# A change to a kernel

A Trainium2 kernel in raw Bass. Each change is traced through the code before it is run; then its result is given, and at the end why.

## The inputs

From the reference program:

~~~python
kernel_name = 'mk_gnn_ffn_d4_gnn_r64_41c606'
~~~

The reference program's inputs, by name, type and shape:

~~~text
x: float32 [128, 512]
src: int32 [2048]
dst: int32 [2048]
edge_weight: float32 [2048]
L0_gnn_emb_1: float32 [512, 128]
L0_gnn_emb_2: float32 [512, 128]
L0_gnn_alpha_p: float32 [1]
L0_gnn_beta_p: float32 [1]
L0_ffn_Wg: float32 [512, 8]
L0_ffn_W1: float32 [8, 512, 1024]
L0_ffn_b1: float32 [8, 1024]
L0_ffn_W2: float32 [8, 1024, 512]
L0_ffn_b2: float32 [8, 512]
L1_gnn_eps: float32 []
L1_gnn_W1: float32 [512, 512]
L1_gnn_b1: float32 [512]
L1_gnn_W2: float32 [512, 512]
L1_gnn_b2: float32 [512]
L1_gnn_gamma: float32 [512]
L1_gnn_beta: float32 [512]
L1_ffn_Wr: float32 [512, 8]
L1_ffn_br: float32 [8]
L1_ffn_W1: float32 [8, 512, 32]
L1_ffn_b1: float32 [8, 32]
L1_ffn_W2: float32 [8, 32, 512]
L1_ffn_b2: float32 [8, 512]
L2_gnn_gate_W: float32 [512, 4]
L2_gnn_gate_b: float32 [4]
L2_gnn_Wl: float32 [4, 2, 512, 512]
L2_gnn_bl: float32 [4, 2, 512]
L2_gnn_Wr: float32 [4, 2, 512, 512]
L2_ffn_rw: float32 [7, 512]
L2_ffn_rb: float32 [7]
L2_ffn_w1: float32 [8, 512, 2048]
L2_ffn_b1: float32 [8, 2048]
L2_ffn_w2: float32 [8, 2048, 512]
L2_ffn_b2: float32 [8, 512]
L3_gnn_Wq: float32 [512, 512]
L3_gnn_Wk: float32 [512, 512]
L3_gnn_Wv: float32 [512, 512]
L3_gnn_Wo: float32 [512, 512]
L3_gnn_ln1_g: float32 [512]
L3_gnn_ln1_b: float32 [512]
L3_gnn_ln2_g: float32 [512]
L3_gnn_ln2_b: float32 [512]
L3_gnn_W1: float32 [512, 32]
L3_gnn_b1: float32 [32]
L3_gnn_W2: float32 [32, 512]
L3_gnn_b2: float32 [512]
L3_ffn_gate_w: float32 [8, 512]
L3_ffn_w1: float32 [8, 1024, 512]
L3_ffn_w2: float32 [8, 512, 1024]
L3_ffn_sg_gate: float32 [1024, 512]
L3_ffn_sg_up: float32 [1024, 512]
L3_ffn_sg_down: float32 [512, 1024]
~~~

## The kernel

This version passes the check below. Parts that the changes do not touch are left out, as marked.

~~~python
from contextlib import ExitStack
import concourse.bass as bass
from concourse import mybir
P = 128
D = 512
KC = D // P
NE = 2048
EC = NE // P
RAW_SLOTS = 8
SPLIT_SLOTS = 4
BRIDGE = {"l0g": 0, "l0f": 4, "l1f": 37, "l2g": 23, "l2f": 30, "l3g": 28, "l3f": 40}
SIM_AT = 12
FIRST_HOTS = 2
EARLY_COUNTS = 4
AHEAD = 2
# ... lines 16 to 18 left out
DK = D // HEADS
# ... lines 20 to 32 left out
G_L3G = G_L2F + 64
G_L3F = G_L3G + 4
CHUNKS = G_L3F + 38
class Pipe:
    def __init__(self, tag, g0, n, per_expert, turned, summed, act, lead=0, selected=None):
        self.tag, self.g0, self.n, self.U = tag, g0, n, per_expert
        self.turned = turned
        self.summed = summed
        self.act, self.lead = act, lead
        self.route = lead or 1
        self.selected = selected
    def chunk(self, s):
        if self.lead:
            return self.g0 + 2 * s if s <= self.n else self.g0 + 2 * self.n + (s - self.n)
        if s < 2:
            return self.g0 + s
        return self.g0 + 2 * (s - 1) if s <= self.n else self.g0 + 2 * self.n - 1
    def loops(self):
        return (self.n - 4) // 4
L0F = Pipe("l0f", G_L0F, 16, 2, 0, 1, ACT.Gelu_apprx_tanh, selected=0)
# ... lines 53 to 78 stand in the diff
STAGES = {
    "var": NORMED, "rstd": NORMED,
    "xn": LAYERS, "xt": LAYERS,
# ... lines 82 to 89 left out
def nth(stage, tag):
    return STAGES[stage].index(tag) + 1
def agg_slot(e):
    return 0 if e == 2 else 1
def at(count, per, it):
    return count if it is None else count + per * it
def gnn_ffn_kernel(nc, A, out):
    with ExitStack() as ctx:
# ... lines 98 to 102 left out
        def sm(name):
            if name not in named:
                named[name] = ctx.enter_context(nc.semaphore("s_" + name))
            return named[name]
        raw = sb("raw", [P, RAW_SLOTS, KC, D])
        w_hi = sb("w_hi", [P, SPLIT_SLOTS, KC, D], F32R)
        w_lo = sb("w_lo", [P, SPLIT_SLOTS, KC, D], F32R)
        X = sb("X", [P, D])
        XN = sb("XN", [P, D])
        XT = sb("XT", [P, KC, P])
        x_hi = sb("x_hi", [P, KC, P], F32R)
        x_lo = sb("x_lo", [P, KC, P], F32R)
# ... lines 115 to 117 left out
        aggT_hi = sb("aggT_hi", [P, 2, KC, P], F32R)
        aggT_lo = sb("aggT_lo", [P, 2, KC, P], F32R)
        bias_hl = sb("bias_hl", [P, BL_COL + D], F32R)
        scratch = sb("scratch", [P, 4 * D])
        affine = sb("affine", [P, 4, D])
# ... lines 123 to 129 left out
        ident = sb("ident", [P, P])
# ... lines 131 to 155 left out
        mv = sb("mv", [P, 2])
        rstd = sb("rstd", [P, 2])
        mhalf = sb("mhalf", [P, 1])
        half = sb("half", [16, 2])
        src_hot = raw[:, RAW_SLOTS - 2].rearrange("p c n -> p (c n)").rearrange("p (k n) -> p k n", n=P)
        dst_hot = raw[:, RAW_SLOTS - 1].rearrange("p c n -> p (c n)").rearrange("p (k n) -> p k n", n=P)
        weight_hot = affine[:].rearrange("p c n -> p (c n)").rearrange("p (k n) -> p k n", n=P)
        sel_raw = h[:].rearrange("p b n -> p (b n)")
# ... lines 164 to 170 stand in the diff
        wt = [bank("wt0"), bank("wt1")]
        ms = bank("ms")
        landed = [sm(f"landed{i}") for i in range(RAW_SLOTS)]
        w_hi_ready = sm("w_hi_ready")
        blocked_hi = sm("blocked_hi")
        w_lo_ready = sm("w_lo_ready")
        blocked_lo = sm("blocked_lo")
        w_blocked = sm("w_blocked")
        w_turned = sm("w_turned")
        chunk_done = sm("chunk_done")
        h_ready = sm("h_ready")
# ... lines 182 to 187 left out
        def wait_rounded(engine, g, quarters=4, it=None):
            before, per_loop = rounded(g)
            engine.wait_ge(blocked_hi if blocked(g) else w_hi_ready, at(4 * before + quarters, 4 * per_loop, it))
        def wait_split(engine, g, quarters=4, it=None):
            before, per_loop = rounded(g)
            engine.wait_ge(blocked_lo if blocked(g) else w_lo_ready, at(4 * before + quarters, 4 * per_loop, it))
        block = ctx.enter_context(nc.Block())
        def w1_unit(w, U, u, it):
            wv = w.rearrange("e (c p) n -> e p c n", p=P)
            return wv[at(u // U, 4 // U, it)][:, :, (u % U) * D:(u % U + 1) * D]
# ... lines 198 to 208 stand in the diff
                sp.dma_start(ends_i[:, n], A[name].rearrange("(p k) -> p k", p=P)).then_inc(sm("edges_in"), 16)
            sp.dma_start(ends[:, 2], A["edge_weight"].rearrange("(p k) -> p k", p=P)).then_inc(sm("edges_in"), 16)
            def small(dst, src, sem):
                sp.dma_start(dst, src).then_inc(sm(sem), 16)
            def early_loads(g):
# ... lines 214 to 223 left out
                if g == RAW_SLOTS - 2:
                    sp.wait_ge(sm("hot_used"), EC)
                    sp.wait_ge(sm("counted"), EC)
# ... lines 227 to 240 left out
                if g == RAW_SLOTS + 2:
                    sp.wait_ge(sm("l0g_x12"), 1)
                    for c in range(KC):
                        small(side[:, c].rearrange("p (e n) -> p e n", n=H1),
                              A["L1_ffn_W1"][:, c * P:(c + 1) * P, :].rearrange("e p n -> p e n"), "l1f_w1")
            def load(g, source, it=None):
# ... lines 247 to 282 stand in the diff
                with sp.Fori(0, pipe.loops() - (peeled - 4) // 4) as it:
                    for s in range(peeled, peeled + 4):
                        step(s, it)
                for s in range(4 + 4 * pipe.loops(), pipe.n + 2):
                    step(s)
# ... lines 288 to 292 left out
            for s in range(E4 + 2):
                for e, layer in ((s, 0), (s - 2, 1)):
                    if 0 <= e < E4:
                        load(g, square(A["L2_gnn_Wr"][e, layer]))
                        load(g + 1, square(A["L2_gnn_Wl"][e, layer]))
                        g += 2
            steps(L2F, lambda u, it: w1_unit(A["L2_ffn_w1"], 4, u, it),
# ... lines 300 to 307 stand in the diff
        @block.gpsimd
        def _(pool):
# ... lines 310 to 320 left out
            def inv_std(tag):
                pool.wait_ge(sm("var"), nth("var", tag))
                link(pool.tensor_scalar(rstd[:, 0:1], mv[:, 1:2], LN_EPS, None, ALU.add))
                pool.tensor_tensor(rstd[:, 1:2], rstd[:, 0:1], mhalf[:], ALU.pow).then_inc(sm("rstd"), 1)
# ... lines 325 to 336 left out
            link(pool.memset(half[:], 1.0))
            link(pool.affine_select(out=half[:, 0:1], in_=half[:, 0:1], compare_op=ALU.is_gt, fill=0.0, base=-7,
# ... lines 339 to 358 stand in the diff
        @block.scalar
        def _(act):
            def small(dst, src, sem):
                act.dma_start(dst, src).then_inc(sm(sem), 16)
            small(X[:], A["x"], "x_in")
# ... lines 364 to 366 left out
            for i, name in enumerate(("L0_gnn_alpha_p", "L0_gnn_beta_p", "L1_gnn_eps")):
                small(scal[:, i:i + 1], A[name].partition_broadcast(P), "scal_in")
            def round_block(g, q, it=None):
# ... lines 370 to 389 stand in the diff
            def round_x(tag, plain):
                act.wait_ge(sm("xt"), nth("xt", tag))
                act.activation(x_hi[:], tp[:].rearrange("p (c n) -> p c n", n=P), ACT.Copy).then_inc(sm("xhi"), 1)
                if plain:
                    act.wait_ge(sm("xlo"), nth("xlo", tag))
                    act.activation(XT[:], tp[:].rearrange("p (c n) -> p c n", n=P), ACT.Copy).then_inc(
                        sm("xt32"), 1)
            def round_turned(ready, bank_ap, dst, done):
                act.wait_ge(sm(ready), 1)
                act.activation(dst, bank_ap[:].rearrange("p (c n) -> p c n", n=P), ACT.Copy).then_inc(sm(done), 1)
            def pipeline(pipe, after0):
                def select(q, it=None):
# ... lines 402 to 404 left out
                    act.activation(sel[:, q % 2], src.bitcast(F32), ACT.Copy).then_inc(sel_ready, 1)
                def step(s, it=None):
                    g = pipe.chunk(s)
                    if pipe.selected is not None and s % 2 == 0 and s < pipe.n and (s >= 4 or s == 0):
# ... lines 409 to 417 stand in the diff
                            g += 1
# ... lines 419 to 445 stand in the diff
                    for s in range(4, 8):
                        step(s, it)
                for s in range(4 + 4 * pipe.loops(), pipe.n + 2):
                    step(s)
            def exp_logits(tag, E):
                act.wait_ge(sm("max"), nth("max", tag))
                act.activation(row[:, 1, 0:E], row[:, 0, 0:E], ACT.Exp, bias=row[:, 7, 0:1],
                               accum_out=row[:, 7, 1:2]).then_inc(sm("exp"), 1)
            def halve_bias(cols, raw_cols):
                act.activation(bias_hl[0:16, cols], scratch[0:16, raw_cols], ACT.Copy).then_inc(sm("bias_hi"), 1)
# ... lines 456 to 461 left out
            act.activation(sel_all[:].rearrange("p e n -> p (e n)"), sel_raw, ACT.Copy).then_inc(sm("sel_all"), 1)
# ... lines 463 to 466 left out
            act.wait_ge(sm("xt"), nth("xt", "l0g"))
            act.activation(XT[:], tp[:].rearrange("p (c n) -> p c n", n=P), ACT.Copy).then_inc(sm("xt32"), 1)
# ... lines 469 to 472 left out
            act.activation(h[:, 0, 0:2 * P], pre[0][:, 0:2 * P], ACT.Copy).then_inc(sm("l0g_x12s"), 1)
            act.wait_ge(sm("max"), nth("max", "l0g"))
# ... lines 475 to 519 left out
            for s in range(E4 + 2):
# ... lines 521 to 537 left out
                if s >= 2:
# ... lines 539 to 541 left out
                    act.wait_ge(chunk_done, g + 2)
# ... lines 543 to 559 left out
            act.wait_ge(chunk_done, G_L3G + 1)
            act.activation(h[:, 0], pre[0][:], ACT.Copy).then_inc(sm("l3g_q"), 1)
            act.wait_ge(chunk_done, G_L3G + 2)
            act.activation(h[:, 1], pre[1][:], ACT.Copy).then_inc(sm("l3g_k"), 1)
            act.wait_ge(sm("l3g_qT"), 1)
            act.activation(scratch[:, 2 * D:3 * D], tp[:], ACT.Copy).then_inc(sm("l3g_qTs"), 1)
            def turned_pair(g, first):
                if first == 0:
                    act.wait_ge(chunk_done, g - SPLIT_SLOTS + 1)
                for q in (first, first + 1):
                    round_turned_quarter(g, q)
            def exp_half(p):
# ... lines 572 to 614 stand in the diff
                passes = [(xs_hi, hi, k) for k in range(KC)] + [(xs_hi, lo, k) for k in range(KC)] + [
                    (xs_lo, hi, k) for k in range(KC)]
                wait_rounded(pe, g, 4, it)
                for i, (xs, ws, k) in enumerate(passes):
                    if i % 3 == 0 and turned_within(g) is not None:
                        turn_weights(turned_within(g), i // 3, it)
                    if i == KC:
                        wait_split(pe, g, 4, it)
                    if i == 2 * KC and low is not None:
                        pe.wait_ge(low[0], low[1])
                    last = pe.matmul(dst, xs[:, k], ws[:, k], start=start and i == 0,
                                     stop=stop and i == len(passes) - 1 and bias is None)
                if bias is not None:
                    pair, rows, halves = bias
                    if g in (G_L0F, G_L2F):
                        pe.wait_ge(*((sm("l0_bias"), 1) if g == G_L0F else (sm("l2_bias"), 4)))
                    pe.wait_ge(sel_ready, pair)
                    last = pe.matmul(dst, rows, halves, start=False, stop=True)
                last.then_inc(chunk_done, 1)
            def turn(dst, src, done, n=KC):
                for c in range(n):
                    last = pe.transpose(dst[:, c * P:(c + 1) * P], src[:, c * P:(c + 1) * P], ident[:])
                last.then_inc(done, 1)
            def keep_clock(n):
                for _ in range(n):
                    pe.transpose(ms[:, 0:P], ident[:], ident[:])
            def turn_x(tag):
# ... lines 642 to 650 stand in the diff
                    last = pe.matmul(ms[:, 0:E], XT[:, c], w[:, c, 0:E], start=c == 0, stop=c == KC - 1)
                last.then_inc(sm("logits"), 1)
            def turn_gates(tag, n):
                pe.wait_ge(sm("gates"), nth("gates", tag))
                pe.transpose(ms[0:n, 0:P], gates[:, 0:n], ident[:]).then_inc(sm("gT"), 1)
            def seed(tag, dst):
                pe.wait_ge(sm("gTs"), nth("gTs", tag))
                return pe.matmul(dst, gT[:], b2[0:E8, :], start=True, stop=tag != "l1f")
            def pipeline(pipe, router, seeded, between=None):
                def step(s, it=None):
                    g = pipe.chunk(s)
                    low = None
                    if s == 0:
                        pe.wait_ge(sm("xhi"), nth("xhi", pipe.tag))
# ... lines 665 to 674 stand in the diff
                            col = (s % pipe.U) * D
                            bias = (at(pipe.selected + s // 2 + 1, 2, it), sel[:, (s // 2) % 2],
                                    bias_hl[:, col:col + D])
                        product(g, pre[s % 2][:], x_hi, x_lo, True, True, it, bias, low)
# ... lines 679 to 683 left out
                    if 1 <= s <= pipe.n:
                        if s - 1 < pipe.lead:
                            pe.wait_ge(sm("shared_ready"), s)
                        else:
                            pe.wait_ge(h_ready, at(pipe.turned + s - pipe.lead, 4, it))
                        if pipe.turned + s - 1 > 0:
                            pe.wait_ge(hT_lo_ready, at(pipe.turned + s - 1, 4, it))
                        turn(tp, h[:, (s - 1) % 2], h_turned)
                    if s >= 2:
                        pe.wait_ge(hT_hi_ready, at(pipe.turned + s - 1, 4, it))
                        if s % 2 == 0 and s >= 4:
                            pe.wait_ge(y_summed, at(pipe.summed + (s - 4) // 2, 2, it))
# ... lines 696 to 808 left out
            for s in range(E4 + 2):
# ... lines 810 to 829 left out
                if s >= 2:
# ... lines 831 to 835 left out
                    product(g, y[s % 2][:], hT_hi[:, s % 2], hT_lo[:, s % 2], False, False,
                            low=(sm("l2g_h_lo"), s - 1))
                    pe.wait_ge(sm("l2g_agg_hi"), s - 1)
                    product(g + 1, y[s % 2][:], aggT_hi[:, agg_slot(s - 2)], aggT_lo[:, agg_slot(s - 2)], False, True,
                            low=(sm("l2g_agg_lo"), s - 1))
# ... lines 841 to 845 left out
            pe.wait_ge(sm("xhi"), nth("xhi", "l3g"))
            product(G_L3G, pre[0][:], x_hi, x_lo, True, True, low=(sm("xlo"), nth("xlo", "l3g")))
            product(G_L3G + 1, pre[1][:], x_hi, x_lo, True, True)
            pe.wait_ge(sm("l3g_q"), 1)
# ... lines 850 to 857 stand in the diff
                for p in range(2):
                    rows = slice(p * DK, (p + 1) * DK)
                    last = pe.matmul(pre[p][:, j * P:(j + 1) * P], scratch[rows, 2 * D + j * P:2 * D + (j + 1) * P],
                                     scratch[rows, 3 * D + j * P:3 * D + (j + 1) * P], start=True, stop=True)
# ... lines 862 to 870 left out
            def weigh_values(p):
                pe.wait_ge(sm("l3g_pTs"), p + 1)
                for j in range(HEADS // 2):
                    i, hd = 4 * p + j, 2 * j + p
                    last = pe.matmul(pre[p][:, j * (DK + 1):(j + 1) * (DK + 1)], probs_T[:, i * P:(i + 1) * P],
# ... lines 876 to 883 stand in the diff
            weigh_values(0)
            weigh_values(1)
# ... lines 886 to 907 stand in the diff
        def _(dve):
# ... lines 909 to 915 left out
            def statistics(tag, src):
                link(dve.bn_stats(st[:], src))
                dve.bn_aggr(mv[:], st[:]).then_inc(sm("var"), 1)
            def centre_scale(tag, dst, src, gamma):
                dve.wait_ge(sm("var"), nth("var", tag))
# ... lines 921 to 928 left out
            def normalise_x(tag):
                dve.wait_ge(sm("rstd"), nth("rstd", tag))
                dve.tensor_scalar(XN[:], X[:], mv[:, 0:1], rstd[:, 1:2], ALU.subtract, ALU.mult).then_inc(sm("xn"), 1)
            def low_x(tag):
                dve.wait_ge(sm("xhi"), nth("xhi", tag))
                dve.tensor_tensor(x_lo[:], chunks4(tp), x_hi[:].bitcast(F32), ALU.subtract).then_inc(
                    sm("xlo"), 1)
            def low_turned(ready, bank_ap, hi, dst, done):
                dve.wait_ge(sm(ready), 1)
                dve.tensor_tensor(dst, chunks4(bank_ap), hi.bitcast(F32), ALU.subtract).then_inc(sm(done), 1)
            def split_quarter(g, q):
                wait_rounded(dve, g)
# ... lines 941 to 969 stand in the diff
                                      ALU.subtract).then_inc(w_lo_ready, 4)
            def top(values, E, k, src, dst):
# ... lines 972 to 981 left out
            def logits_in(tag, E, bias=None):
                dve.wait_ge(sm("logits"), nth("logits", tag))
# ... lines 984 to 987 left out
            def negative_max(tag, E):
                link(dve.reduce_max(row[:, 7, 2:3], row[:, 0, 0:E], AX_X))
                dve.tensor_scalar(row[:, 7, 0:1], row[:, 7, 2:3], -1.0, None, ALU.mult).then_inc(sm("max"), 1)
            def softmax_top(tag, E, k):
                dve.wait_ge(sm("exp"), nth("exp", tag))
# ... lines 993 to 995 left out
            def copy_gates(tag):
                dve.wait_ge(sm("gT"), nth("gT", tag))
                dve.tensor_copy(gT[:], ms[0:E8, 0:P]).then_inc(sm("gTs"), 1)
# ... lines 999 to 1017 stand in the diff
                        dve.wait_ge(hT_hi_ready, at(pipe.turned + s, 4, it))
                        dve.tensor_tensor(hT_lo[:, (s - 1) % 2], chunks4(tp), hT_hi[:, (s - 1) % 2].bitcast(F32),
                                          ALU.subtract).then_inc(hT_lo_ready, 1)
                    if s < pipe.lead:
                        dve.wait_ge(sm("gate_ready"), s + 1)
                        dve.wait_ge(chunk_done, pipe.chunk(s) + 2)
                        dve.tensor_tensor(h[:, s % 2], h[:, s % 2], y[s % 2][:], ALU.mult).then_inc(
                            sm("shared_ready"), 1)
                    if s == pipe.route == 1:
                        router()
# ... lines 1028 to 1034 stand in the diff
                        dve.wait_ge(sm("seed"), nth("seed", pipe.tag))
                        dve.tensor_tensor(X[:], X[:], wt[0][:], ALU.add).then_inc(y_summed, 1)
                    if between is not None and it is None:
                        between(s)
                def add_pair(q, it=None):
                    last = pipe.chunk(2 * q + 3) + (1 if 2 * q + 3 < pipe.n else 0)
                    dve.wait_ge(chunk_done, at(last + 1, 8, it))
                    dve.wait_ge(y_summed, at(pipe.summed + q, 2, it)) if pipe.summed + q > 0 else None
# ... lines 1043 to 1241 left out
            split_chunk(G_L3G + 1)
            low_x("l3g")
            split_chunk(G_L3G + 2)
# ... lines 1245 to 1252 stand in the diff
                hs = slice(4 * p, 4 * p + 4)
                link(dve.scalar_tensor_tensor(out=S[:, hs], in0=chunks4(pre[p]), scalar=DK ** -0.5,
                                              in1=pen[:].unsqueeze(1).broadcast_to([P, 4, P]), op0=ALU.mult,
                                              op1=ALU.add))
                link(dve.reduce_max(row[:, 0, hs], S[:, hs], AX_X))
                dve.tensor_tensor(S[:, hs], S[:, hs], row[:, 0, hs].unsqueeze(2).broadcast_to([P, 4, P]),
                                  ALU.subtract).then_inc(sm("l3g_centred"), 1)
            dve.memset(values[:, :, DK:DK + 1], 1.0).then_inc(sm("l3g_ones"), 1)
            for p in range(2):
                dve.wait_ge(sm("l3g_pT"), p + 1)
                dve.tensor_tensor(side[:, 2 * p:2 * p + 2].rearrange("p c n -> p (c n)").rearrange(
                    "p (c n) -> p c n", n=P), chunks4((tp, y[1])[p]), c_sd[:].unsqueeze(1).broadcast_to([P, 4, P]),
                    ALU.mult).then_inc(sm("l3g_pTs"), 1)
            for p in range(2):
                hs = slice(4 * p, 4 * p + 4)
                dve.wait_ge(sm("l3g_av"), p + 1)
                sums = pre[p][:, 0:4 * (DK + 1)].rearrange("t (j d) -> t j d", d=DK + 1)
                link(dve.tensor_scalar(row[:, 2, hs].unsqueeze(2), sums[:, :, DK:DK + 1], 1e-30, None, ALU.max))
                link(dve.reciprocal(row[:, 3, hs], row[:, 2, hs]))
# ... lines 1272 to 1284 stand in the diff
            dve.wait_ge(sm("affine_l3"), 64)
# ... lines 1286 to 1315 stand in the diff
                dve.wait_ge(sm("exp"), nth("exp", "l3f"))
                link(top(row[:, 0, 0:E8], E8, 2, row[:, 1, 0:E8], row[:, 2, 0:E8]))
# ... lines 1318 to 1344 left out
~~~

## The check

Each version is built for the chip and then run in the instruction-level simulator with its race detector on. The run must end, and the outputs must be finite and agree with the reference within bounds. A version can fail by a data race, a semaphore race, a deadlock, NaN or inf, wrong values, a read of memory that it has not written, or a refusal by the build. The simulator fills memory that was never written with NaN and refuses most reads of bytes that still belong to an earlier tile.

## Change 1, to the kernel above

~~~diff
--- before.py
+++ after.py
@@ -53,26 +53,36 @@
 L2F = Pipe("l2f", G_L2F, 32, 4, 16, 1 + 8 + 1, ACT.Gelu, selected=8)
 L3F = Pipe("l3f", G_L3F, 18, 2, 16 + 32, 1 + 8 + 1 + 16, ACT.Silu, lead=2)
 BL_COL = 2048
-def multiplies_x(g):
-    o = g - G_L3F
-    return o < 2 * L3F.lead or (o < 2 * L3F.n and o % 2 == 0)
+def down_chunk(v):
+    return G_L3F + 2 * v + 5 if v < L3F.n - 2 else G_L3F + 2 * L3F.n + v - (L3F.n - 2)
+BLOCKED = [down_chunk(v) for v in range(L3F.n)]
 def blocked(g):
-    return G_L3F <= g < G_L3F + 2 * L3F.n and (g - G_L3F) % 2 == 0
+    return g in BLOCKED
 def turned(g):
     return G_L1G <= g < G_L2G or (G_L3F <= g < CHUNKS and not blocked(g))
 TURNED = [g for g in range(CHUNKS) if turned(g)]
-BLOCKED = [g for g in range(CHUNKS) if blocked(g)]
 LOOP_TURNED, LOOP_BLOCKED = 4, 4
 def turned_within(g):
     if g == G_L1G - 1:
         return G_L1G
-    return g + AHEAD if g + AHEAD > G_L3F + 3 and turned(g + AHEAD) else None
+    return g + AHEAD if g + AHEAD > G_L3F + 2 and turned(g + AHEAD) else None
+def raw_slot(g):
+    if blocked(g):
+        v = BLOCKED.index(g)
+        return 2 + 2 * (v // 2 % 2)
+    if g < G_L3F + 2 * L3F.lead:
+        return g % RAW_SLOTS
+    return (6, 7, 0, 1)[((g - G_L3F) // 2 - 2) % 4]
 def rounded(g):
     if blocked(g):
         return BLOCKED.index(g), LOOP_BLOCKED
     return g - sum(b < g for b in BLOCKED), LOOP_TURNED if g >= G_L3F else 8
 def arrived(g):
-    return sum(64 if blocked(c) else 16 for c in range(g % RAW_SLOTS, g + 1, RAW_SLOTS))
+    total = 0
+    for c in range(CHUNKS):
+        if raw_slot(c) == raw_slot(g) and (c <= g) and not (blocked(c) and BLOCKED.index(c) % 2):
+            total += 64 if c >= G_L3F else 16
+    return total
 NORMED = ["l0g", "l0f", "l1g", "l1g_out", "l1f", "l2g", "l2f", "l3g", "l3g_mid", "l3g_out", "l3f"]
 LAYERS = [t for t in NORMED if "_" not in t]
 PRODUCTS = [t for t in LAYERS if t not in ("l0g", "l1f")]
@@ -164,7 +174,7 @@
         cmp = mat_b[:].rearrange("p (a n) -> p a n", a=2)
         weighted = side[:].rearrange("p c n -> p (c n)")
         values = scratch[:, 2 * D:2 * D + HEADS * (DK + 1)].rearrange("p (h d) -> p h d", d=DK + 1)
-        w_blocks = scratch[:].rearrange("p (c n) -> p c n", c=KC)
+        w_blocks = [scratch[:].rearrange("p (c n) -> p c n", c=KC), affine]
         pre = [bank("pre0"), bank("pre1")]
         tp = bank("tp")
         y = [bank("y0"), bank("y1")]
@@ -198,11 +208,10 @@
         def w2_unit(w, U, u, it):
             wv = w.rearrange("e (k c p) n -> e p k c n", c=KC, p=P)
             return wv[at(u // U, 4 // U, it)][:, u % U]
-        def blocks_of(w):
-            return w.rearrange("(b j) (q m) -> q j b m", j=32, m=P)
-        def w1_blocks(w, u, it):
-            wv = w.rearrange("e (k b j) (q m) -> e k q j b m", k=2, j=32, m=P)
-            return wv[at(u // 2, 2, it)][u % 2]
+        def half_rows(w, u):
+            return w.rearrange("(q u c i) n -> u c q i n", q=4, u=2, i=32)[u]
+        def both_halves(w):
+            return w.rearrange("(b j) (q m) -> q j b m", j=32, m=2 * P)
         @block.sync
         def _(sp):
             for n, name in ((0, "src"), (1, "dst")):
@@ -247,36 +256,34 @@
                 if it is None and g <= RAW_SLOTS + 2:
                     early_loads(g)
                 if g >= RAW_SLOTS or it is not None:
-                    if blocked(g - RAW_SLOTS):
-                        before = BLOCKED.index(g - RAW_SLOTS)
-                        sp.wait_ge(w_blocked, at(4 * (before + 1), 4 * LOOP_BLOCKED, it))
-                    else:
-                        wait_split(sp, g - RAW_SLOTS, 4, it)
-                if blocked(g):
-                    for q in range(4):
-                        dst = raw[32 * q:32 * q + 32, g % RAW_SLOTS].rearrange("j c n -> j (c n)")
-                        sp.dma_start(dst.rearrange("j (b m) -> j b m", m=P), source[q]).then_inc(
-                            landed[g % RAW_SLOTS], 16)
+                    wait_split(sp, g - RAW_SLOTS, 4, it)
+                sp.dma_start(raw[:, g % RAW_SLOTS], source).then_inc(landed[g % RAW_SLOTS], 16)
+            def load_up(g, rows, it=None):
+                if g < G_L3F + 2 * L3F.lead:
+                    wait_split(sp, g - RAW_SLOTS)
                 else:
-                    sp.dma_start(raw[:, g % RAW_SLOTS], source).then_inc(landed[g % RAW_SLOTS], 16)
+                    sp.wait_ge(w_turned, at(4 * (TURNED.index(g) - 3), 4 * LOOP_TURNED, it))
+                for c in range(KC):
+                    sp.dma_start(raw[:, raw_slot(g), c], rows[c]).then_inc(landed[raw_slot(g)], 16)
+            def load_down(v, columns, it=None):
+                slot = raw_slot(BLOCKED[v])
+                if v < 4:
+                    wait_split(sp, G_L3G + slot - 1)
+                else:
+                    sp.wait_ge(w_blocked, at(4 * (v - 2), 4 * LOOP_BLOCKED, it))
+                for q in range(4):
+                    dst = raw[32 * q:32 * q + 32, slot:slot + 2].rearrange("j s c n -> j (s c n)")
+                    sp.dma_start(dst.rearrange("j (b m) -> j b m", m=2 * P), columns[q]).then_inc(landed[slot], 16)
             def square(w):
                 return w.rearrange("(c p) n -> p c n", p=P)
             def steps(pipe, w1, w2):
                 def step(s, it=None):
                     g = pipe.chunk(s)
                     if s < pipe.n:
-                        if s < pipe.lead:
-                            for i, w in enumerate(("L3_ffn_sg_gate", "L3_ffn_sg_up")):
-                                rows = A[w][s * D:(s + 1) * D, :]
-                                load(g + i, blocks_of(rows) if blocked(g + i) else square(rows))
-                            return
-                        load(g, w1(s - pipe.lead, it), it)
+                        load(g, w1(s, it), it)
                         g += 1
                     if s >= 2:
-                        if s - 2 < pipe.lead:
-                            load(g, square(A["L3_ffn_sg_down"][:, (s - 2) * D:(s - 1) * D]))
-                        else:
-                            load(g, w2(s - 2 - pipe.lead, it), it)
+                        load(g, w2(s - 2, it), it)
                 peeled = 8 if pipe.g0 == 0 else 4
                 for s in range(peeled):
                     step(s)
@@ -300,8 +307,25 @@
                   lambda u, it: w2_unit(A["L2_ffn_w2"], 4, u, it))
             for i, name in enumerate(("L3_gnn_Wq", "L3_gnn_Wk", "L3_gnn_Wv", "L3_gnn_Wo")):
                 load(G_L3G + i, square(A[name]))
-            steps(L3F, lambda u, it: w1_blocks(A["L3_ffn_w1"], u, it),
-                  lambda u, it: w1_unit(A["L3_ffn_w2"], 2, u, it))
+            def shared_step(s, it=None):
+                g = L3F.chunk(s)
+                if s < 2:
+                    load_up(g, half_rows(A["L3_ffn_sg_gate"], s))
+                    load_up(g + 1, half_rows(A["L3_ffn_sg_up"], s))
+                    return
+                if s < L3F.n:
+                    load_up(g, half_rows(A["L3_ffn_w1"][at((s - 2) // 2, 2, it)], s % 2), it)
+                if s == 2:
+                    load_down(0, both_halves(A["L3_ffn_sg_down"]))
+                elif s % 2 == 0:
+                    load_down(s - 2, both_halves(A["L3_ffn_w2"][at((s - 4) // 2, 2, it)]), it)
+            for s in range(8):
+                shared_step(s)
+            with sp.Fori(0, L3F.loops() - 1) as it:
+                for s in range(8, 12):
+                    shared_step(s, it)
+            for s in range(4 + 4 * L3F.loops(), L3F.n + 2):
+                shared_step(s)
             sp.wait_ge(y_summed, L3F.summed + L3F.n // 2)
             sp.dma_start(out, X[:]).then_inc(sm("out_written"), 16)
             sp.wait_ge(sm("out_written"), 16)
@@ -339,20 +363,15 @@
                                     pattern=[[0, 1]], channel_multiplier=1))
             pool.affine_select(out=half[:, 1:2], in_=half[:, 1:2], compare_op=ALU.is_gt, fill=-1.0, base=8,
                                pattern=[[0, 1]], channel_multiplier=-1).then_inc(sm("half"), 1)
-            def split_block(g, it=None, quarters=range(4)):
-                for q in quarters:
+            def split_block(g, it=None):
+                for q in range(4):
                     wait_rounded(pool, g, q + 1, it)
-                    pool.tensor_tensor(w_lo[:, g % SPLIT_SLOTS, q], w_blocks[:, q],
+                    pool.tensor_tensor(w_lo[:, g % SPLIT_SLOTS, q], w_blocks[BLOCKED.index(g) % 2][:, q],
                                        w_hi[:, g % SPLIT_SLOTS, q].bitcast(F32), ALU.subtract).then_inc(blocked_lo, 1)
             for tag in NORMED[1:]:
-                if tag == "l3g_mid":
-                    split_block(BLOCKED[0], quarters=range(3))
                 inv_std(tag)
-                if tag == "l3g_mid":
-                    pool.wait_ge(sm("l3g_mid"), 1)
-                    split_block(BLOCKED[0], quarters=range(3, 4))
-                    split_block(BLOCKED[1], quarters=range(1))
-            split_block(BLOCKED[1], quarters=range(1, 4))
+            split_block(BLOCKED[0])
+            split_block(BLOCKED[1])
             with pool.Fori(0, (len(BLOCKED) - 2) // LOOP_BLOCKED) as it:
                 for g in BLOCKED[2:2 + LOOP_BLOCKED]:
                     split_block(g, it)
@@ -370,20 +389,19 @@
                 if q == 0:
                     act.wait_ge(chunk_done, at(g - SPLIT_SLOTS + 1, 8, it))
                 act.wait_ge(w_blocked, at(4 * BLOCKED.index(g) + q + 1, 4 * LOOP_BLOCKED, it))
-                act.activation(w_hi[:, g % SPLIT_SLOTS, q], w_blocks[:, q], ACT.Copy).then_inc(blocked_hi, 1)
+                act.activation(w_hi[:, g % SPLIT_SLOTS, q], w_blocks[BLOCKED.index(g) % 2][:, q],
+                               ACT.Copy).then_inc(blocked_hi, 1)
             def round_turned_quarter(g, q, it=None):
                 act.wait_ge(w_turned, at(4 * TURNED.index(g) + q + 1, 4 * LOOP_TURNED, it))
                 act.activation(w_hi[:, g % SPLIT_SLOTS, q], wt[q % 2][:], ACT.Copy).then_inc(w_hi_ready, 1)
-            def round_chunk(g, it=None, also=None):
-                if g >= CHUNKS or blocked(g):
+            def round_chunk(g, it=None):
+                if g >= G_L3F:
                     return
                 if g >= SPLIT_SLOTS or it is not None:
                     act.wait_ge(chunk_done, at(g - SPLIT_SLOTS + 1, 8, it))
                 if turned(g):
                     for q in range(4):
                         round_turned_quarter(g, q, it)
-                        if also is not None:
-                            round_block(also, q, it)
                 else:
                     act.wait_ge(landed[g % RAW_SLOTS], at(arrived(g), 16, it))
                     act.activation(w_hi[:, g % SPLIT_SLOTS], raw[:, g % RAW_SLOTS], ACT.Copy).then_inc(w_hi_ready, 4)
@@ -409,9 +427,8 @@
                         select(s // 2, it)
                         if s == 0:
                             select(1)
-                    also = g + 4 if blocked(g + 4) else None
-                    if s < pipe.lead:
-                        lead_step(s, g, also)
+                    if pipe.lead:
+                        shared_step(s, g, it)
                     else:
                         if s < pipe.n:
                             round_chunk(g + AHEAD, it)
@@ -419,27 +436,40 @@
                         if 1 <= s <= pipe.n:
                             high_turned(s, it)
                         if s < pipe.n:
-                            act.wait_ge(chunk_done, at(pipe.chunk(s) + 1, 8, it))
-                            act.activation(h[:, s % 2], pre[s % 2][:], pipe.act).then_inc(h_ready, 1)
+                            activate(s, it)
                         if s >= 2:
-                            if s == pipe.route:
-                                after0()
-                            round_chunk(g + AHEAD, it, also)
-                        if s == pipe.route == 1:
+                            round_chunk(g + AHEAD, it)
+                        if s == pipe.route:
                             after0()
+                def activate(s, it=None):
+                    act.wait_ge(chunk_done, at(pipe.chunk(s) + 1, 8, it))
+                    act.activation(h[:, s % 2], pre[s % 2][:], pipe.act).then_inc(
+                        sm("gate_ready") if s < pipe.lead else h_ready, 1)
                 def high_turned(s, it=None):
                     act.wait_ge(h_turned, at(pipe.turned + s, 4, it))
                     act.activation(hT_hi[:, (s - 1) % 2], tp[:].rearrange("p (c n) -> p c n", n=P),
                                    ACT.Copy).then_inc(hT_hi_ready, 1)
-                def lead_step(s, g, also):
-                    act.wait_ge(chunk_done, g + 1)
-                    act.activation(h[:, s % 2], pre[s % 2][:], pipe.act).then_inc(sm("gate_ready"), 1)
+                def shared_step(s, g, it=None):
                     if s == 0:
+                        activate(s)
+                    turning = G_L3F + 3 if s == 0 else turned_within(g) if s < pipe.n else None
+                    if turning is not None:
+                        act.wait_ge(chunk_done, at(turning - SPLIT_SLOTS + 1, 8, it))
+                    v = s if s == pipe.n - 1 else s - 1
+                    for q in range(4):
+                        if turning is not None:
+                            round_turned_quarter(turning, q, it)
+                        if 0 <= v < pipe.n and s < pipe.n:
+                            round_block(BLOCKED[v], q, it)
+                    if 0 < s < pipe.n:
+                        activate(s, it)
+                    if 1 <= s <= pipe.n:
+                        high_turned(s, it)
+                    if s == pipe.n - 2:
                         for q in range(4):
-                            round_block(also, q)
-                    else:
-                        round_chunk(g + 1 + AHEAD, None, also)
-                        high_turned(s)
+                            round_block(BLOCKED[s], q)
+                    if s == pipe.route:
+                        after0()
                 for s in range(4):
                     step(s)
                 with act.Fori(0, pipe.loops()) as it:
@@ -572,43 +602,37 @@
                 act.wait_ge(sm("l3g_centred"), p + 1)
                 act.activation(scratch[:, p * D:p * D + D], scratch[:, p * D:p * D + D], ACT.Exp).then_inc(
                     sm("l3g_exp"), 1)
-            turned_pair(G_L3F + 1, 0)
+            turned_pair(G_L3F, 0)
             exp_half(0)
             act.wait_ge(chunk_done, G_L3G + 3)
             act.wait_ge(sm("l3g_scores"), 1)
             act.activation(values[:, :, 0:DK], y[0][:].rearrange("p (h d) -> p h d", d=DK), ACT.Copy).then_inc(
                 sm("l3g_v"), 1)
             exp_half(1)
-            turned_pair(G_L3F + 1, 2)
+            turned_pair(G_L3F, 2)
             round_turned("l3g_aT", tp, hT_hi[:, 0], "l3g_aThi")
-            for q in range(4):
-                round_block(G_L3F, q)
-            turned_pair(G_L3F + 3, 0)
+            turned_pair(G_L3F + 1, 0)
             act.wait_ge(sm("l3g_midT"), 1)
             act.activation(XT[:], tp[:].rearrange("p (c n) -> p c n", n=P), ACT.Copy).then_inc(sm("l3g_midTs"), 1)
+            turned_pair(G_L3F + 1, 2)
             act.wait_ge(sm("l3g_f1"), 1)
             act.activation(fT[0:32, :], ms[0:32, 0:P], ACT.Relu, bias=l3b1[:, 0:1]).then_inc(sm("l3g_f1s"), 1)
-            for q in range(3):
-                round_block(G_L3F + 2, q)
-            turned_pair(G_L3F + 3, 2)
-            round_x("l3f", False)
-            round_turned("l3f_plain_turned", pre[1], aggT_hi[:, 0], "l3f_plain_hi")
-            act.wait_ge(sm("l3f_plain_lo"), 1)
-            act.activation(XT[:], pre[1][:].rearrange("p (c n) -> p c n", n=P), ACT.Copy).then_inc(sm("xt32"), 1)
-            round_block(G_L3F + 2, 3)
+            turned_pair(G_L3F + 2, 0)
+            turned_pair(G_L3F + 2, 2)
+            round_x("l3f", True)
             pipeline(L3F, lambda: exp_logits("l3f", E8))
         @block.tensor
         def _(pe):
             def turn_weights(g, q, it=None):
                 if q == 0:
-                    pe.wait_ge(landed[g % RAW_SLOTS], at(arrived(g), 16, it))
+                    pe.wait_ge(landed[raw_slot(g)], at(arrived(g), 64 if g >= G_L3F else 16, it))
                 if q >= 2:
                     wait_split(pe, g, q - 1, it)
                 elif TURNED.index(g) > 0:
                     wait_split(pe, TURNED[TURNED.index(g) - 1], q + 3, it)
                 for c in range(KC):
                     last = pe.transpose(wt[q % 2][:, c * P:(c + 1) * P],
-                                        raw[:, g % RAW_SLOTS, c, q * P:(q + 1) * P], ident[:])
+                                        raw[:, raw_slot(g), c, q * P:(q + 1) * P], ident[:])
                 last.then_inc(w_turned, 1)
             def product(g, dst, xs_hi, xs_lo, start, stop, it=None, bias=None, low=None):
                 hi, lo = w_hi[:, g % SPLIT_SLOTS], w_lo[:, g % SPLIT_SLOTS]
@@ -642,9 +666,6 @@
                 keep_clock(BRIDGE[tag])
                 pe.wait_ge(sm("xn"), nth("xn", tag))
                 turn(tp, XN, sm("xt"))
-                if tag == "l3f":
-                    pe.wait_ge(sm("l3f_plain"), 1)
-                    turn(pre[1], h[:, 1], sm("l3f_plain_turned"))
             def logits(tag, w, E):
                 pe.wait_ge(sm("xt32"), nth("xt32", tag))
                 for c in range(KC):
@@ -665,10 +686,7 @@
                         low = (sm("xlo"), nth("xlo", pipe.tag))
                     if s < pipe.lead:
                         product(g, pre[s % 2][:], x_hi, x_lo, True, True, low=low)
-                        if s == 0:
-                            pe.wait_ge(sm("l3f_plain_hi"), 1)
-                        product(g + 1, y[s % 2][:], aggT_hi[:, 0], aggT_lo[:, 0], True, True,
-                                low=(sm("l3f_plain_lo"), 1) if s == 0 else None)
+                        product(g + 1, y[s % 2][:], x_hi, x_lo, True, True)
                     elif s < pipe.n:
                         bias = None
                         if pipe.selected is not None:
@@ -850,8 +868,8 @@
             turn(tp, h[:, 0], sm("l3g_qT"))
             pe.wait_ge(sm("l3g_k"), 1)
             turn(y[1], h[:, 1], sm("l3g_kT"))
-            turn_weights(G_L3F + 1, 0)
-            turn_weights(G_L3F + 1, 1)
+            turn_weights(G_L3F, 0)
+            turn_weights(G_L3F, 1)
             pe.wait_ge(sm("l3g_qTs"), 1)
             pe.wait_ge(sm("l3g_kTs"), 1)
             for j in range(HEADS // 2):
@@ -876,8 +894,8 @@
                                      values[:, hd], start=True, stop=True)
                 last.then_inc(sm("l3g_av"), 1)
             turn_exps(0)
-            turn_weights(G_L3F + 1, 2)
-            turn_weights(G_L3F + 1, 3)
+            turn_weights(G_L3F, 2)
+            turn_weights(G_L3F, 3)
             turn_exps(1)
             pe.wait_ge(sm("l3g_v"), 1)
             pe.wait_ge(sm("l3g_ones"), 1)
@@ -886,22 +904,26 @@
             keep_clock(6)
             pe.wait_ge(sm("l3g_a"), 2)
             turn(tp, h[:, 0], sm("l3g_aT"))
+            turn_weights(G_L3F + 1, 0)
             pe.wait_ge(sm("l3g_aThi"), 1)
             product(G_L3G + 3, pre[1][:], hT_hi[:, 0], hT_lo[:, 0], True, True, low=(sm("l3g_aTlo"), 1))
-            turn_weights(G_L3F + 3, 0)
-            turn_weights(G_L3F + 3, 1)
-            keep_clock(25)
+            turn_weights(G_L3F + 1, 1)
+            turn_weights(G_L3F + 1, 2)
+            keep_clock(24)
             pe.wait_ge(sm("l3g_mid"), 1)
             turn(tp, h[:, 1], sm("l3g_midT"))
+            turn_weights(G_L3F + 1, 3)
             pe.wait_ge(sm("l3g_midTs"), 1)
             pe.wait_ge(sm("l3_small_in"), 64)
             for c in range(KC):
                 last = pe.matmul(ms[0:32, 0:P], l3w1[:, c], XT[:, c], start=c == 0, stop=c == KC - 1)
             last.then_inc(sm("l3g_f1"), 1)
+            turn_weights(G_L3F + 2, 0)
             pe.wait_ge(sm("l3g_f1s"), 1)
             pe.matmul(y[0][:], fT[:], b2[:], start=True, stop=True).then_inc(sm("l3g_f2"), 1)
-            turn_weights(G_L3F + 3, 2)
-            turn_weights(G_L3F + 3, 3)
+            turn_weights(G_L3F + 2, 1)
+            turn_weights(G_L3F + 2, 2)
+            turn_weights(G_L3F + 2, 3)
             turn_x("l3f")
             pipeline(L3F, lambda: logits("l3f", rwT[:, 1], E8), False)
         @block.vector
@@ -941,29 +963,26 @@
                 dve.tensor_tensor(w_lo[:, g, q], raw[:, g, q], w_hi[:, g, q].bitcast(F32),
                                   ALU.subtract).then_inc(w_lo_ready, 1)
             def transpose_block(g, q, it=None):
+                v, slot = BLOCKED.index(g), raw_slot(g)
                 if q == 0:
-                    dve.wait_ge(landed[g % RAW_SLOTS], at(arrived(g), 64, it))
-                if g > BLOCKED[0]:
-                    wait_split(dve, BLOCKED[BLOCKED.index(g) - 1], q + 1, it)
-                source = raw[:, g % RAW_SLOTS].rearrange("p c n -> p (c n)").rearrange(
-                    "p (b c i) -> p c b i", c=KC, i=32)
-                dve.transpose(w_blocks[:, q].rearrange("p (b j) -> p b j", j=32), source[:, q]).then_inc(w_blocked, 1)
-            def transpose_blocks(g):
-                for q in range(4):
-                    transpose_block(g, q)
+                    dve.wait_ge(landed[slot], at(arrived(g), 64, it))
+                if v >= 2:
+                    wait_split(dve, BLOCKED[v - 2], q + 1, it)
+                source = raw[:, slot:slot + 2].rearrange("p s c n -> p (s c n)").rearrange(
+                    "p (b c i) -> p c b i", c=2 * KC, i=32)
+                dve.transpose(w_blocks[v % 2][:, q].rearrange("p (b j) -> p b j", j=32),
+                              source[:, v % 2 * KC + q]).then_inc(w_blocked, 1)
             def split_turned_quarter(g, q, it=None):
                 wait_rounded(dve, g, q + 1, it)
                 dve.tensor_tensor(w_lo[:, g % SPLIT_SLOTS, q], wt[q % 2][:], w_hi[:, g % SPLIT_SLOTS, q].bitcast(F32),
                                   ALU.subtract).then_inc(w_lo_ready, 1)
-            def split_chunk(g, it=None, also=None):
-                if g >= CHUNKS or blocked(g):
+            def split_chunk(g, it=None):
+                if g >= G_L3F:
                     return
                 i = g % SPLIT_SLOTS
                 if turned(g):
                     for q in range(4):
                         split_turned_quarter(g, q, it)
-                        if also is not None and q < 3:
-                            transpose_block(also, q + 1, it)
                 else:
                     wait_rounded(dve, g, 4, it)
                     dve.tensor_tensor(w_lo[:, i], raw[:, g % RAW_SLOTS], w_hi[:, i].bitcast(F32),
@@ -999,19 +1018,18 @@
             def pipeline(pipe, router, per_gate, seeded, between=None):
                 def step(s, it=None):
                     g = pipe.chunk(s)
-                    also = g + 4 if blocked(g + 4) else None
+                    if pipe.lead:
+                        turning = G_L3F + 3 if s == 0 else turned_within(g) if s < pipe.n else None
+                        for q in range(4):
+                            if turning is not None:
+                                split_turned_quarter(turning, q, it)
+                            if s < pipe.n:
+                                transpose_block(BLOCKED[s], q, it)
                     if s < pipe.n:
                         split_chunk(g + AHEAD, it)
                         g += 1
-                    if also is not None:
-                        transpose_block(also, 0, it)
                     if s == pipe.route == 2:
                         router()
-                    if s == 0 and pipe.lead:
-                        for q in range(1, 4):
-                            transpose_block(also, q)
-                    elif s < pipe.lead:
-                        split_chunk(g + AHEAD, None, also)
                     if s == 3 and seeded:
                         copy_gates(pipe.tag)
                     if 1 <= s <= pipe.n:
@@ -1028,7 +1046,7 @@
                     if s % 2 == 0 and s >= 4 and not pipe.lead:
                         add_pair((s - 4) // 2, it)
                     if s >= 2 and g + AHEAD not in (G_L1G + 1, G_L3G + 1):
-                        split_chunk(g + AHEAD, it, also)
+                        split_chunk(g + AHEAD, it)
                     if s % 2 == 0 and s >= 4 and pipe.lead:
                         add_pair((s - 4) // 2, it)
                     if s == 3 and seeded:
@@ -1245,8 +1263,8 @@
             split_chunk(G_L3G + 3)
             dve.wait_ge(sm("l3g_kT"), 1)
             dve.tensor_copy(scratch[:, 3 * D:4 * D], y[1][:]).then_inc(sm("l3g_kTs"), 1)
-            split_turned_quarter(G_L3F + 1, 0)
-            split_turned_quarter(G_L3F + 1, 1)
+            split_turned_quarter(G_L3F, 0)
+            split_turned_quarter(G_L3F, 1)
             dve.wait_ge(sm("l3g_scores"), 1)
             S = scratch[:, 0:2 * D].rearrange("p (i n) -> p i n", n=P)
             for p in range(2):
@@ -1272,13 +1290,9 @@
                 dve.tensor_tensor(h[:, 0].rearrange("t (j p d) -> t p j d", p=2, d=DK)[:, p], sums[:, :, 0:DK],
                                   row[:, 3, hs].unsqueeze(2).broadcast_to([P, 4, DK]), ALU.mult).then_inc(
                     sm("l3g_a"), 1)
-                if p == 0:
-                    transpose_block(G_L3F, 0)
-            split_turned_quarter(G_L3F + 1, 2)
-            split_turned_quarter(G_L3F + 1, 3)
+                split_turned_quarter(G_L3F, 2 + p)
             low_turned("l3g_aThi", tp, hT_hi[:, 0], hT_lo[:, 0], "l3g_aTlo")
-            for q in range(1, 4):
-                transpose_block(G_L3F, q)
+            split_turned_quarter(G_L3F + 1, 0)
             dve.wait_ge(chunk_done, G_L3G + 4)
             link(dve.tensor_tensor(h[:, 1], XN[:], pre[1][:], ALU.add))
             statistics("l3g_mid", h[:, 1])
@@ -1286,30 +1300,24 @@
             link(centre_scale("l3g_mid", h[:, 1], h[:, 1], affine[:, 0]))
             dve.wait_ge(sm("rstd"), nth("rstd", "l3g_mid"))
             times_rstd_plus(h[:, 1], h[:, 1], affine[:, 1]).then_inc(sm("l3g_mid"), 1)
-            split_turned_quarter(G_L3F + 3, 0)
-            split_turned_quarter(G_L3F + 3, 1)
+            split_turned_quarter(G_L3F + 1, 1)
+            split_turned_quarter(G_L3F + 1, 2)
             link(dve.tensor_tensor(X[:], X[:], affine[:, 3], ALU.add))
-            for q in range(3):
-                transpose_block(G_L3F + 2, q)
+            split_turned_quarter(G_L3F + 1, 3)
+            split_turned_quarter(G_L3F + 2, 0)
             dve.wait_ge(sm("l3g_mid"), 1)
             dve.wait_ge(sm("l3g_f2"), 1)
             link(dve.tensor_tensor(h[:, 1], h[:, 1], y[0][:], ALU.add))
             statistics("l3g_out", h[:, 1])
             link(centre_scale("l3g_out", h[:, 1], h[:, 1], affine[:, 2]))
+            split_turned_quarter(G_L3F + 2, 1)
             dve.wait_ge(sm("rstd"), nth("rstd", "l3g_out"))
             link(times_rstd_plus(X[:], h[:, 1], X[:]))
             statistics("l3f", X[:])
-            split_turned_quarter(G_L3F + 3, 2)
-            dve.wait_ge(sm("rstd"), nth("rstd", "l3f"))
-            dve.tensor_scalar(XN[:].rearrange("p (c q i) -> p q c i", c=KC, i=32),
-                              X[:].rearrange("p (q c i) -> p q c i", c=KC, i=32), mv[:, 0:1], rstd[:, 1:2],
-                              ALU.subtract, ALU.mult).then_inc(sm("xn"), 1)
-            dve.tensor_scalar(h[:, 1], X[:], mv[:, 0:1], rstd[:, 1:2], ALU.subtract, ALU.mult).then_inc(
-                sm("l3f_plain"), 1)
-            split_turned_quarter(G_L3F + 3, 3)
+            split_turned_quarter(G_L3F + 2, 2)
+            normalise_x("l3f")
+            split_turned_quarter(G_L3F + 2, 3)
             low_x("l3f")
-            low_turned("l3f_plain_hi", pre[1], aggT_hi[:, 0], aggT_lo[:, 0], "l3f_plain_lo")
-            transpose_block(G_L3F + 2, 3)
             def route_l3():
                 logits_in("l3f", E8)
                 negative_max("l3f", E8)
~~~

### Trace

1. The diff, hunk by hunk.
   - Constants: `blocked` now names the down chunks (`BLOCKED = [down_chunk(v) ...]`). `raw_slot`, `rounded`, `arrived` and `turned_within` are rewritten.
   - `w_blocks` becomes two buffers, `scratch` and `affine`.
   - DRAM views: `half_rows`, `both_halves`.
   - SP: `load_up`, `load_down` and `shared_step`; semaphores `landed`, `w_turned`, `w_blocked`; raw slots 2-5 (pairs) and 6, 7, 0, 1.
   - Pool: `split_block` reads `w_blocks[v % 2]` and writes `w_lo[:, g % SPLIT_SLOTS]`; its prologue is moved.
   - ACT: `round_block`, a new `shared_step`, a new prologue, and `round_x("l3f", True)`.
   - : `turn_weights` by `raw_slot`; the plain-x path is removed; turns for offsets 0, 1, 2 now stand in the attention phase.
   - DVE: `transpose_block` on pairs, the pipeline, and the l3g sequence.

2. Chunk numbering, as offsets from `G_L3F`, with n=18. Up chunks are 0, 2, ..., 34, plus lead seconds 1 and 3. `down_chunk(v)` gives 5, 7, ..., 35 for v=0..15, then 36 and 37 for v=16, 17. `Pipe.chunk` gives 36 at s=18 and 37 at s=19, so the products use the same numbers. The blocked spacing is 2 up to v=15 and 1 after it. Every loop that assumes 8 chunks per 4 blocked units has to stop before v=16.

3. Raw slots. `load_down` for v<4 waits `wait_split(sp, G_L3G + slot - 1)`. This frees slots 2-3 after G_L3G+1 and 4-5 after G_L3G+3 if G_L3G is 2 mod 8; its definition is partly left out. Offsets 0-3 then sit in 6, 7, 0, 1, matching `(6, 7, 0, 1)` for offsets 4, 6, 8, 10. Offset 4 waits `w_turned` for four quarters of offset 0, the previous user of slot 6. v=4 waits `w_blocked >= 8`, which is v=0 and v=1 fully transposed. Each load adds 64, and `arrived` with step 64 agrees. This closes, given that residue.

4. Do the layouts agree? `half_rows` puts row 256q+128u+32c+i on partition 32q+i of piece c. After the PE turn, hidden column 128c+32q+i holds it, and hT places it at partition 32q+i, chunk c. On the down side, raw partition 32q'+j holds W2[32b+j, 256q'+m]. `source[:, v % 2 * KC + q]` picks m=128u+32q+i, and the 32×32 transpose gives out[32q'+i, 32b+j]. These agree. The up DMA has a [4,32,512] source and a [128,512] destination with equal element counts; the Trainium skill does not say whether the builder accepts that.

5. Are `scratch` and `affine` free when reused? `transpose_block(BLOCKED[0])` now runs at pipeline step 0. By then DVE has waited `l3g_scores`, `l3g_pT` and `l3g_av`, which cover the PE readers of scratch. `affine[:, 2]` is last read on DVE in `link(centre_scale("l3g_out", ...))`, and `link` makes DVE wait for it before step 1. Later, v waits `wait_split(dve, BLOCKED[v - 2], q + 1, it)`, so Pool has finished that buffer's quarter. This closes.

6. Does the attention phase deadlock? PE `turn_weights(G_L3F + 1, 0)` needs offset 0's split quarter 3, given by `split_turned_quarter(G_L3F, 2 + p)`. Those need ACT's `turned_pair(G_L3F, 2)`, which follows `exp_half(1)`. ACT's `turned_pair(G_L3F + 1, 0)` blocks on quarter 1 until after PE's G_L3G+3 product. That product needs only `l3g_aThi` and `l3g_aTlo`, both issued earlier. Offset 1 quarter 3 and offset 2 chain the same way through `l3g_midTs`, `l3g_f1s` and `l3g_f2`. No cycle appears.

7. `round_x("l3f", True)`: ACT reads `tp` for x_hi, DVE reads it for x_lo, and ACT reads it again after waiting `xlo`. Two engines do not read the bank together. PE's overwrite of `tp` at s=1 waits `shared_ready`, which follows `gate_ready` from a later ACT instruction; the ACT queue is FIFO. Closed.

8. ACT's pipeline loop. At s=4..7, v=3..6 (offsets 11, 13, 15, 17). With 3 trips it ends at s=15, v=14. v=15, 16, 17 are rounded in the unrolled tail with their true slots. DVE's v=16, 17 use no split slot, and its waits are counts. Both survive the irregular end.

9. Pool's loop: does it also leave v=16, 17 to a tail? The lines are `with pool.Fori(0, (len(BLOCKED) - 2) // LOOP_BLOCKED)` over `BLOCKED[2:2 + LOOP_BLOCKED]`. That is 16//4 = 4 trips over Python values at offsets 9, 11, 13, 15, and nothing follows before the scalar block. The slot `g % SPLIT_SLOTS` is fixed at trace time. Trip it=3 handles v=14, 15, 16, 17 with the slots of 9, 11, 13, 15, equivalent to 33, 35, 37, 39. The first two are right. v=16 is really offset 36 and v=17 offset 37.
   With base b = G_L3F, v=16 uses slot (b+1)%4 instead of b%4, and v=17 uses (b+3)%4 instead of (b+1)%4. The mismatch holds for every b. The old even offsets 0..34 were uniform, so the old loop was exact.

10. What does the wrong slot touch? For v=16, Pool writes `w_lo[:, (b+1)%4]`. That slot holds offset 33 (v=14), which PE reads in the down product of s=16. Pool waits only `blocked_hi` for v=16. ACT raises that in `if s == pipe.n - 2: ... round_block(BLOCKED[s], q)`, whose wait is `chunk_done >= 36-3 = b+33`: offset 32 finished, not 33. The preceding `high_turned(16)` waits `h_turned`, which PE raises before product 33. DVE's transposes of v=16 depend on landing, on v=14's split and on offset 34's turn inside product 32. So no wait makes Pool's write follow PE's read of `lo` in product 33.

11. Is there a second effect? Pool's v=16 also reads `w_hi` in slot (b+1)%4, which ACT's v=17 round rewrites at s=17. `round_block(BLOCKED[17])` waits `chunk_done` and `w_blocked`; of Pool's splits, w_blocked for v=17 waits only v=15's. That is another unordered pair. Product 36 would read offset 32's stale low half from slot b%4, which is finite but wrong. Counts on `blocked_lo` still reach their values, so nothing hangs.

12. Weighing. The Pool write into the live `w_lo` slot of offset 33, against PE's matmul reads, is unordered on every schedule and arises during the run, before the stale operand affects the output. Wrong values would follow only if the detector missed it. The unmatched DMA shapes in `load_up` leave a small chance of a build refusal. The forecast is a data race on `w_lo` near the end of the last pipeline.

Verdict before the run: it fails with a data race (chance of passing: 4 in 100).

### Result

The version failed with a data race.

~~~text
RaceCondition: Single-core race (core 0)
WRITE(w_lo) without proper synchronization with prior op READ(w_lo) which is PE instruction #2883, but this WRITE is only synchronized with PE instructions through #2878.
Prior Instruction I-3830 :  PE Matmult wait:S[s_blocked_lo]>=60 out=[dt.float32@y1_set:[[512, 128], [1, 512]]] in=[dt.float32r@w_lo_set+6144:[[8192, 128], [1, 512]], dt.float32r@hT_hi_set:[[1024, 128], [1, 128]]] start_tensor_calc=False stop_tensor_calc=False tile_size=(128, 128) tile_position=(0, 0) 
Current Instruction I-694 :  PL TensorTensor wait:S[s_blocked_hi]>=R[Pool_tmp_691] out=[dt.float32r@w_lo_set+6144:[[8192, 128], [1, 512]]] in=[dt.float32@scratch_set:[[2048, 128], [1, 512]], dt.float32@w_hi_set+6144:[[8192, 128], [1, 512]]] op=AluOpType.subtract  update:S[s_blocked_lo]++1
~~~

## Trying a fix

Steps 9 and 10 found it: Pool's fourth trip splits v=16 into slot 3 (`w_lo_set+6144`), still read by product 33, whose wait is `s_blocked_lo`>=60. Three trips plus an unrolled tail for v=14 to 17 supply the true slots, curing step 11's pair too.

~~~diff
--- before.py
+++ after.py
@@ -373,7 +373,10 @@
             split_block(BLOCKED[0])
             split_block(BLOCKED[1])
-            with pool.Fori(0, (len(BLOCKED) - 2) // LOOP_BLOCKED) as it:
+            pool_trips = (len(BLOCKED) - 4) // LOOP_BLOCKED
+            with pool.Fori(0, pool_trips) as it:
                 for g in BLOCKED[2:2 + LOOP_BLOCKED]:
                     split_block(g, it)
+            for g in BLOCKED[2 + LOOP_BLOCKED * pool_trips:]:
+                split_block(g)
         @block.scalar
         def _(act):
~~~

Three trips cover v=2 to 13, where four units span eight chunks. The tail splits v=14 to 17 with exact slots and the same `blocked_hi` counts, so 72 increments of `blocked_lo` remain. Pool's v=16 and v=17 writes then follow products 32 and 33 through ACT's `chunk_done` waits. The remaining risk is a second fault in the last steps or in the new weight layout, which the race hid; the recounted layout and counts agree, so a pass is likely. Chance of passing: 88 in 100.

The patched version passed the check.

The pass confirms that three trips and an unrolled tail remove the race and that the new weight layout gives right values; the patched version was not run on a chip. The patch cures the fault: `blocked_hi` for v=16 and v=17 follows ACT's `chunk_done` waits, which now cover the slots Pool writes. It adds no wait to any split and gives up no part of the change; Pool's loop makes one trip fewer, and its four units are unrolled after it. The printed lines show no other place to mend.

## Why change 1 failed

The rule, from the code: a slot traced as `g % SPLIT_SLOTS` inside a loop holds on later trips only if each trip moves every chunk by a multiple of `SPLIT_SLOTS`. The old even offsets 0 to 34 were evenly spaced, so four units always spanned eight chunks, and that protected the loop.

A chip is harmed too: no wait orders the write, and offset 36's low half goes to the wrong slot (not run).

The trace in hindsight. The forecast was right, by the right cause. Steps 9 and 10 decided it.

Step 1 is wrong in one line: it lists `rounded` and `raw_slot` as rewritten, but the diff prints `rounded` as unchanged context, and `raw_slot` is new. No later step rests on that.

Step 6 is false twice: "needs only `l3g_aThi` and `l3g_aTlo`", although `product` also waits in `wait_rounded` and `wait_split` for G_L3G+3; and "offset 0's split quarter 3", although the wait is q + 3 = 3 quarters, the last being index 2. Neither changes its finding.

Step 3's residue and step 8's DVE loop rested on left-out lines; slot 3 fits b = 2 mod 4, which agrees with that residue. The pass settles the DMA shapes doubted in steps 4 and 12. Step 11's second fault is absent from the patched version, where v=16 and v=17 use slots b%4 and (b+1)%4.

To carry over. When a change makes the tail of a chunk sequence irregular, recheck each engine's loop whose slot is fixed at trace time, and compare the last trip's real chunk numbers with the traced ones plus the stride.
